# A change to a kernel

A Trainium2 kernel in raw Bass. Each change is traced through the code before it is run; then its result is given, and at the end why.

## The inputs

The reference program's inputs, by name, type and shape:

~~~text
L0_attn_x: float32 [2, 2048, 256]
L0_attn_ln1_g: float32 [256]
L0_attn_ln1_b: float32 [256]
L0_attn_in_proj_w: float32 [256, 1024]
L0_attn_conv_w: float32 [512, 1, 4]
L0_attn_conv_b: float32 [512]
L0_attn_x_proj_w: float32 [512, 48]
L0_attn_dt_proj_w: float32 [16, 512]
L0_attn_dt_proj_b: float32 [512]
L0_attn_A_log: float32 [512, 16]
L0_attn_D: float32 [512]
L0_attn_out_proj_w: float32 [512, 256]
L0_attn_ln2_g: float32 [256]
L0_attn_ln2_b: float32 [256]
L0_attn_ffn_w1: float32 [256, 1024]
L0_attn_ffn_b1: float32 [1024]
L0_attn_ffn_w2: float32 [1024, 256]
L0_attn_ffn_b2: float32 [256]
L0_ffn_w_gate: float32 [704, 256]
L0_ffn_w_up: float32 [704, 256]
L0_ffn_w_down: float32 [256, 704]
L1_attn_in_proj_weight: float32 [768, 256]
L1_attn_in_proj_bias: float32 [768]
L1_attn_out_proj_weight: float32 [256, 256]
L1_attn_out_proj_bias: float32 [256]
L1_ffn_qweights: int32 [6, 256, 256]
L1_ffn_scales: float32 [6, 256, 16]
L1_ffn_biases: float32 [6, 256]
L1_ffn_lora_a: float32 [6, 32, 256]
L1_ffn_lora_b: float32 [6, 256, 32]
L1_ffn_ln_gamma: float32 [3, 256]
L1_ffn_ln_beta: float32 [3, 256]
~~~

## The kernel

This version passes the check below. Parts that the changes do not touch are left out, as marked.

~~~python
from contextlib import ExitStack
import numpy as np
import concourse.bass as bass
from concourse import mybir
from concourse.alu_op_type import AluOpType as ALU
F32 = mybir.dt.float32
F32R = mybir.dt.float32r
I32 = mybir.dt.int32
ACT = mybir.ActivationFunctionType
AX = mybir.AxisListType
P = 128
B, L, D = 2, 2048, 256
TC = 128
NC = L // TC
TOK = B * TC
DI, NS, RK, NTAP = 512, 16, 16, 4
DG = DI // P
KD = D // P
FF = 1024
FG = FF // P
IQ = 704
IH = IQ // 2
IK = -(-IQ // P)
IL = IQ - (IK - 1) * P
QB = 16
GR = 88
NGP = IQ // GR
NH, HD = 16, 16
QKV = 3 * D
NLIN, LR = 6, 32
EPS = 1e-5
SEG = TC + 1
XW = NTAP - 1 + TC
MAGIC = 1.5 * 2 ** 22
NUDGE = float(1 - 2.0 ** -24)
TAIL = [("ygT0", "act"), ("ygT1", "act"), ("op", "dve")]
# ... lines 37 to 40 left out
FRONT = [("uT", "act"), ("xi0", "act"), ("xi1", "act"), ("z0", "act"), ("z1", "act"), ("xp", "dve"),
         ("dt0", "act"), ("dt1", "act")]
MID = [("xqT", "act")]
for _j in range(2):
    MID += [(f"g{_j}0", "act"), (f"g{_j}1", "act"), (f"u{_j}0", "dve"), (f"u{_j}1", "dve")]
USES = {"T": TAIL, "F": FRONT, "M": MID}
OWN = {"T": -1, "M": 0, "F": 1}
NBANK = 4
def place_of(group, name):
    names = [n for n, _ in USES[group]]
    at = names.index(name)
    who = USES[group][at][1]
    return at + 1, who, sum(w == who for _, w in USES[group][:at + 1])
def count(group, who=None):
    return sum(who is None or w == who for _, w in USES[group])
PER = dict(
    f_stats=4, f_small=10, f_norm=4, conv_done=4 * DG + 1, xc_ready=2, xd_ready=DG, xp_split=1,
    sp_act=2, sp_pool=2, dtw_ready=3,
    bc_spread=NS, bc_sbuf=NS, decay_ready=NS, drive_ready=2 * NS, scan_done=NS, hc_done=NS,
    carry_saved=NS, y_summed=NS + 1,
# ... lines 61 to 66 left out
def value(chunk, name, k):
    return (chunk + 1) * PER[name] + k
def program(nc, x, ln1_g, ln1_b, in_proj_w, conv_w, conv_b, x_proj_w, dt_proj_w, dt_proj_b, A_log, Dskip,
# ... lines 70 to 72 left out
    with ctx:
        def sb(name, shape, dt=F32, stack=ctx):
            return stack.enter_context(nc.sbuf_tensor(name, shape, dt))
        def sem(name):
            return ctx.enter_context(nc.semaphore(name))
# ... lines 78 to 107 left out
        y_ps = [ctx.enter_context(nc.psum_tensor(f"y_ps{j}", [P, DI], F32)) for j in range(B)]
        bc_ps = [ctx.enter_context(nc.psum_tensor(f"bc_ps{k}", [P, 2, TOK], F32)) for k in range(2)]
        bank = [ctx.enter_context(nc.psum_tensor(f"bank{k}", [P, 512], F32)) for k in range(NBANK)]
        S = {name: sem(name) for name in PER}
# ... lines 112 to 114 left out
        def fp4_dve_scale(v, src, rows, nb, amax, scl, rcp, done, wait):
            v.tensor_reduce(out=amax, in_=src, op=ALU.max, axis=AX.X, apply_absolute_value=True).then_inc(*done)
            wait()
            v.tensor_scalar(scl, amax, 1.0 / 6.0, 1e-12, ALU.mult, ALU.max).then_inc(*done)
            wait()
            v.reciprocal(rcp, scl).then_inc(*done)
            wait()
            v.tensor_scalar(rcp, rcp, NUDGE, None, ALU.mult).then_inc(*done)
# ... lines 123 to 198 left out
                def _(sp):
                    with nc.allow_non_contiguous_dma(reason="vectors laid one element a partition, once"):
                        for dst, src in loads:
                            sp.dma_start(dst, src).then_inc(c_load, 16)
# ... lines 203 to 227 left out
                    def wait_prep():
                        n_prep[0] += 1
                        dve.wait_ge(c_prep, n_prep[0])
# ... lines 231 to 340 left out
        def pool_waits():
            k = carriers[0] % 8
            carriers[0] += 1
            nc.gpsimd.tensor_tensor(idle[:, k:k + 1], zero8[:, 0:1], zero8[:, 1:2], ALU.add)
        def dve_waits():
            k = 8 + carriers[1] % 8
            carriers[1] += 1
            nc.vector.tensor_copy(idle[:, k:k + 1], zero8[:, 0:1])
        def filled(group, chunk, name):
            return S["pe_" + group], value(chunk, "pe_" + group, place_of(group, name)[0])
        def emptied(group, chunk, name):
            _, who, k = place_of(group, name)
            return S[f"{who}_{group}"], value(chunk, f"{who}_{group}", k)
        def bank_order(kind):
            order = []
            for s in range(NS):
                order += [("T", n) for n in PE_SLOT.get(s, []) if kind in ("loop", "last", "after_tail")]
                order += [("F", n) for n in PE_SLOT_F.get(s, []) if kind in ("start", "first", "loop")]
                order += [("M", n) for n in PE_SLOT_M.get(s, []) if kind in ("first", "loop", "last")]
            return order
        PE_SLOT = {1: ["ygT0", "ygT1"], 2: ["op"], 4: ["u2T", "hqT0", "hqT1", "hqT2", "f10", "f11"],
                   5: ["f12", "f13", "dn"], 6: ["f2"], 8: ["xn1T", "b0a"],
                   9: ["qkv0", "qkv1", "qkv2", "qkv3"], 10: ["b0T"], 11: ["b0b"],
                   12: ["ctxT", "h1T", "b1a", "ao"], 13: ["b1T", "b1b"], 14: ["h2T", "b2a"], 15: ["b2T", "b2b"]}
        PE_SLOT_F = {4: ["uT"], 5: ["xi0", "xi1"], 6: ["z0", "z1"], 7: ["xp"], 8: ["dt0", "dt1"]}
        PE_SLOT_M = {13: ["xqT"], 14: ["g00", "g01", "u00", "u01"], 15: ["g10", "g11", "u10", "u11"]}
        BANK = {}
        for kind in ("start", "first", "loop", "last", "after_tail"):
            order = bank_order(kind)
            for n, use in enumerate(order):
                BANK[kind, use] = (n - len(order)) % NBANK
        assert [n for _, n in bank_order("after_tail")] == [n for n, _ in TAIL]
        assert [n for _, n in bank_order("start")] == [n for n, _ in FRONT]
        assert all([n for _, n in bank_order(k)[-4:]] == ["g10", "g11", "u10", "u11"] for k in ("first", "loop", "last"))
        def pe_body(pe, c, p, scan, tail, front, kind):
            t = nc.tensor
            tc, fc, q = c - 1, c + 1, 1 - p
            last_use = {}
            if kind != "start":
                before = "start" if kind == "first" else "loop"
                for g, name in bank_order(before)[-4:]:
                    last_use[BANK[before, (g, name)]] = (g, OWN[g] - 1, name)
            def ranks(group, name, need):
                g, at, n = last_use.get(BANK[kind, (group, name)], (group, None, name))
                last = (at, g, place_of(g, n)[1], place_of(g, n)[2]) if at is not None else None
                ask = (OWN[need[0]], need[0], place_of(*need)[1], place_of(*need)[2]) if need else None
                if last and ask and last[1:3] == ask[1:3]:
                    last = ask = max(last, ask)
                return last, ask
            def needed(group, name, need):
                at, g, who, k = ranks(group, name, need)[1]
                return S[f"{who}_{g}"], value(c + at, f"{who}_{g}", k)
            def bank_free(group, name, need=None):
                last = ranks(group, name, need)[0]
                if last is None:
                    return S["act_" + group], value(c + OWN[group], "act_" + group, 0)
                at, g, who, k = last
                return S[f"{who}_{g}"], value(c + at, f"{who}_{g}", k)
            def next_bank(group, name):
                k = BANK[kind, (group, name)]
                last_use[k] = (group, OWN[group], name)
                return bank[k]
            def turn(dst, pieces, group):
                for n, src in enumerate(pieces):
                    rows = src.shape[1]
                    last = t.transpose(dst[0:rows, n * P:(n + 1) * P], src, ident[:, :])
                last.then_inc(S["pe_" + group], 1)
            def tokens(dst, lhs, rhs, kp, cols, group):
                for j in range(B):
                    for k in range(kp):
                        last = t.matmul(dst[:, j * cols:(j + 1) * cols], lhs(k, j), rhs(k),
                                        start=(k == 0 and j == 0), stop=(k == kp - 1), skip_group_check=True)
                last.then_inc(S["pe_" + group], 1)
            def tile_of(buf):
                return lambda k, j: buf[:, k, j * P:(j + 1) * P]
            def tail_use(name):
# ... lines 417 to 426 left out
                    tokens(dst, tile_of(yg_t), lambda k: w_out[:, k, :], DG, D, "T")
# ... lines 428 to 432 left out
                elif name[:2] == "f1":
# ... lines 434 to 437 left out
                    for a in range(2):
                        for k in range(KD):
                            last = t.matmul(dst[:, a * TOK:(a + 1) * TOK],
                                            w_f1[:, k, (2 * m + a) * P:(2 * m + a + 1) * P], op_a[:, k, :],
                                            start=(k == 0 and a == 0), stop=(k == KD - 1), skip_group_check=True)
                    last.then_inc(S["pe_T"], 1)
                elif name == "f2":
# ... lines 445 to 447 left out
                    tokens(dst, tile_of(wide), lambda k: w_f2[:, k, :], FG, D, "T")
# ... lines 449 to 485 left out
                elif name == "ao":
# ... lines 487 to 489 left out
                    tokens(dst, tile_of(prod), lambda k: w_ao[:, k, :], KD, D, "T")
                elif name[0] == "b" and name[2] == "T":
                    blk = int(name[1])
                    pe.wait_ge(S["t_norm"], value(tc, "t_norm", 6 + 2 * blk))
# ... lines 494 to 508 left out
                    tokens(dst, tile_of(op_a if second else op_b), lambda k: w_l[:, 2 * blk + second, k, :], KD, D, "T")
            def front_use(name):
                if name == "uT":
                    pe.wait_ge(S["f_norm"], value(fc, "f_norm", 2))
                    pe.wait_ge(*bank_free("F", name))
                    dst = next_bank("F", name)
                    turn(dst, [xhf[:, j, k * P:(k + 1) * P] for k in range(KD) for j in range(B)], "F")
                elif name[:2] == "xi":
                    m = int(name[2])
                    pe.wait_ge(*needed("F", name, ("F", "uT")))
                    pe.wait_ge(*bank_free("F", name, ("F", "uT")))
                    dst = next_bank("F", name)
                    for a in range(2):
                        for k in range(KD):
                            last = t.matmul(dst[:, a * TOK:(a + 1) * TOK],
                                            w_in[:, k, (2 * m + a) * P:(2 * m + a + 1) * P], u_t[:, k, :],
                                            start=(k == 0 and a == 0), stop=(k == KD - 1), skip_group_check=True)
                    last.then_inc(S["pe_F"], 1)
                elif name[0] == "z":
                    j = int(name[1])
                    pe.wait_ge(*needed("F", name, ("F", "uT")))
                    pe.wait_ge(*bank_free("F", name, ("F", "uT")))
                    dst = next_bank("F", name)
                    for k in range(KD):
                        last = t.matmul(dst[:, :], u_t[:, k, j * P:(j + 1) * P], w_in[:, k, DI:2 * DI],
                                        start=(k == 0), stop=(k == KD - 1))
                    last.then_inc(S["pe_F"], 1)
                elif name == "xp":
                    pe.wait_ge(S["xc_ready"], value(fc, "xc_ready", 2))
                    pe.wait_ge(*bank_free("F", name))
# ... lines 539 to 568 left out
            def sum_y(src, first, stop):
                for j in range(B):
                    for g in range(DG):
                        last = t.matmul(y_ps[j][:, g * P:(g + 1) * P], src(g, j), ident[:, :],
                                        start=(first and g == 0), stop=stop, is_transpose=IS_T, skip_group_check=True)
                last.then_inc(S["y_summed"], 1)
            def broadcast(chunk, par, n):
                pe.wait_ge(S["bc_sbuf"], value(chunk, "bc_sbuf", n - 1))
                for k, r in enumerate((n, NS + n)):
                    last = t.matmul(bc_ps[n % 2][:, k, :], pick[:, r:r + 1].to_broadcast([64, P]), bc[par][:, :],
                                    start=(k == 0), stop=True, skip_group_check=True)
                last.then_inc(S["bc_spread"], 1)
            for s in range(NS):
                if tail and s == 0:
                    pe.wait_ge(S["hc_done"], value(tc, "hc_done", NS))
                    sum_y(lambda g, j: decay[(NS - 1) % 4][:, g * B + j, 1:SEG], False, True)
                if scan and s == 1:
                    pe.wait_ge(S["xd_ready"], value(c, "xd_ready", DG))
                    pe.wait_ge(S["yg_ready"], value(c - 1, "yg_ready", 2))
                    sum_y(lambda g, j: xd[:, g, j * P:(j + 1) * P], True, False)
                if scan and s:
                    pe.wait_ge(S["hc_done"], value(c, "hc_done", s))
                    sum_y(lambda g, j: decay[(s - 1) % 4][:, g * B + j, 1:SEG], False, False)
                if scan and s + 2 < NS:
                    broadcast(c, p, s + 2)
                if front and s >= NS - 2:
                    if s == NS - 2:
                        pe.wait_ge(*emptied("F", fc, "xp"))
                    broadcast(fc, q, s + 2 - NS)
                if tail:
                    for name in PE_SLOT.get(s, []):
                        tail_use(name)
                if front:
                    for name in PE_SLOT_F.get(s, []):
                        front_use(name)
                if scan:
                    for name in PE_SLOT_M.get(s, []):
                        mid_use(name)
        def act_body(act, c, p, scan, tail, front, kind):
            a_ = nc.scalar
            tc, fc, q = c - 1, c + 1, 1 - p
            def two(dst, src, func, scale, bias, group):
                for k in range(2):
                    last = a_.activation(dst(k), src[:, k * TOK:(k + 1) * TOK], func, scale=scale(k), bias=bias(k))
                last.then_inc(S["act_" + group], 1)
            def norm(dst, src, mv_sm, sem_, scale, bias, inc):
                for j in range(B):
                    a_.activation(dst[:, j, :], src[:, j, :], ACT.Identity, scale=mv_sm[:, scale, j:j + 1],
                                  bias=mv_sm[:, bias, j:j + 1]).then_inc(S[inc], 1)
            def state(chunk, par, n):
                act.wait_ge(S["bc_spread"], value(chunk, "bc_spread", n + 1))
                act.wait_ge(S["drive_ready"], value(chunk, "drive_ready", 2 * (n - 1)))
                act.wait_ge(S["hc_done"], value(chunk, "hc_done", n - 1))
                a_.activation(bc_sb[n % 2][:, :, :], bc_ps[n % 2][:, :, :], ACT.Copy).then_inc(S["bc_sbuf"], 1)
                if n >= 4:
                    act.wait_ge(S["y_summed"], value(chunk, "y_summed", n - 2))
                else:
                    act.wait_ge(S["y_summed"], value(chunk - 1, "y_summed", NS + n - 2))
                for g in range(DG):
                    last = a_.activation(decay[n % 4][:, g * B:(g + 1) * B, 1:SEG],
                                         dt[par][:, g, :].rearrange("p (b t) -> p b t", b=B), ACT.Exp,
                                         scale=aneg[:, g, n:n + 1])
                last.then_inc(S["decay_ready"], 1)
            NORMS = (4, 8, 10, 13, 15)
            def save_carry(chunk, n):
                act.wait_ge(S["scan_done"], value(chunk, "scan_done", n + 1))
                a_.activation(carry[:, n, :], drive[n % 2][:, :, SEG - 1], ACT.Copy).then_inc(S["carry_saved"], 1)
            for s in range(NS):
                if tail and s in NORMS:
                    n = NORMS.index(s)
                    act.wait_ge(S["t_small"], value(tc, "t_small", 4 * (n + 1)))
                    if n == 1:
                        norm(h, x1, t_sm, None, 1, 3, "t_norm")
                    else:
                        norm(xht, s0, t_sm, None, 1, 3, "t_norm")
                if scan and s + 1 < NS:
                    state(c, p, s + 1)
                if front and s == NS - 1:
                    act.wait_ge(S["dtw_ready"], value(fc, "dtw_ready", 3))
                    state(fc, q, 0)
                if scan and s:
                    save_carry(c, s - 1)
                if scan and tail and s == 0:
                    save_carry(c - 1, NS - 1)
                if tail:
                    if s == 1:
                        for m in range(2):
                            act.wait_ge(*filled("T", tc, f"ygT{m}"))
                            b_ = bank[BANK[kind, ("T", f"ygT{m}")]]
                            a_.activation(yg_t[:, 2 * m:2 * m + 2, :].rearrange("p a n -> p (a n)"), b_[:, :],
                                               ACT.Copy).then_inc(S["act_T"], 1)
                    if s == 4:
                        act.wait_ge(*filled("T", tc, "u2T"))
                        b_ = bank[BANK[kind, ("T", "u2T")]]
                        two(lambda k: op_a[:, k, :], b_, ACT.Identity, lambda k: g2c[:, k:k + 1],
                            lambda k: b2c[:, k:k + 1], "T")
                    if s == 4:
# ... lines 666 to 697 left out
                            a_.activation(sd[:, 4 + k, :], sd[:, row, :], ACT.Exp, scale=sign * HD ** -0.5)\
                                .then_inc(S["attn_exp"], 1)
                    if s == 12:
                        act.wait_ge(*filled("T", tc, "ctxT"))
                        b_ = bank[BANK[kind, ("T", "ctxT")]]
                        a_.activation(prod[:, :, :].rearrange("p a n -> p (a n)"), b_[:, :], ACT.Copy).then_inc(S["act_T"], 1)
                    for blk, s_t in ((1, 13), (2, 15)):
                        if s == s_t:
                            act.wait_ge(*filled("T", tc, f"b{blk}T"))
                            b_ = bank[BANK[kind, ("T", f"b{blk}T")]]
                            two(lambda k: op_a[:, k, :], b_, ACT.Gelu, lambda k: lgc[:, blk, k:k + 1],
                                lambda k: lbc[:, blk, k:k + 1], "T")
                    if s in (12, 14):
                        act.wait_ge(*filled("T", tc, f"h{(s - 10) // 2}T"))
                        b_ = bank[BANK[kind, ("T", f"h{(s - 10) // 2}T")]]
                        a_.activation(op_b[:, :, :].rearrange("p a n -> p (a n)"), b_[:, :], ACT.Copy).then_inc(S["act_T"], 1)
                if front:
                    if s == 3:
                        if kind != "start":
                            act.wait_ge(*emptied("T", tc, "op"))
                        act.wait_ge(S["f_small"], value(fc, "f_small", 10))
                        act.wait_ge(S["x_loaded"], value(fc, "x_loaded", 16))
                        act.wait_ge(S["pe_F"], value(fc - 1, "pe_F", place_of("F", "uT")[0]))
                        norm(xhf, x_t, f_sm, None, 5, 7, "f_norm")
                        norm(xn[q], x_t, f_sm, None, 1, 6, "f_norm")
                    if s == 4:
                        act.wait_ge(*filled("F", fc, "uT"))
                        b_ = bank[BANK[kind, ("F", "uT")]]
                        two(lambda k: u_t[:, k, :], b_, ACT.Identity, lambda k: g1c[:, k:k + 1],
                            lambda k: b1c[:, k:k + 1], "F")
                    if s == 5:
                        for m in range(2):
                            act.wait_ge(*filled("F", fc, f"xi{m}"))
                            b_ = bank[BANK[kind, ("F", f"xi{m}")]]
                            act.wait_ge(S["conv_done"], value(fc - 1, "conv_done", 4 * DG + 1))
                            a_.activation(xi[:, 2 * m:2 * m + 2, :, NTAP - 1:XW].rearrange("p a b t -> p (a b) t"),
                                               b_[:, :].rearrange("p (a t) -> p a t", t=TC), ACT.Copy).then_inc(S["act_F"], 1)
                    if s == 6:
                        for j in range(B):
                            act.wait_ge(*filled("F", fc, f"z{j}"))
                            b_ = bank[BANK[kind, ("F", f"z{j}")]]
                            if kind != "start":
                                act.wait_ge(S["yg_ready"], value(tc, "yg_ready", 2))
                            a_.activation(sz[q][:, j, :], b_[:, :], ACT.Silu).then_inc(S["act_F"], 1)
                    if s == 7:
                        act.wait_ge(S["conv_done"], value(fc, "conv_done", 4 * DG))
                        for m in range(2):
                            a_.activation(xc[:, 2 * m:2 * m + 2, :], xc[:, 2 * m:2 * m + 2, :], ACT.Silu)\
                                .then_inc(S["xc_ready"], 1)
                    if s == 8:
                        act.wait_ge(*filled("F", fc, "xp"))
                        b_ = bank[BANK[kind, ("F", "xp")]]
                        act.wait_ge(S["bc_spread"], value(c - 1, "bc_spread", NS))
                        a_.activation(bc[q][:, :], b_[0:64, 0:TOK], ACT.Copy)
                        a_.activation(dtl[64:80, :], b_[64:80, 0:TOK], ACT.Copy).then_inc(S["xp_split"], 1)
                    if s == 9:
                        act.wait_ge(S["decay_ready"], value(c - 1, "decay_ready", NS))
                        for m in range(2):
                            act.wait_ge(*filled("F", fc, f"dt{m}"))
                            b_ = bank[BANK[kind, ("F", f"dt{m}")]]
                            if m == 0 and tail:
                                act.wait_ge(S["pe_T"], value(tc, "pe_T", place_of("T", "f2")[0]))
                            for k in range(2):
                                g = 2 * m + k
                                a_.activation(tmp_l[:, g, :], b_[:, k * TOK:(k + 1) * TOK], ACT.Abs, bias=dtb[:, g:g + 1])
                                last = a_.activation(dt[q][:, g, :], b_[:, k * TOK:(k + 1) * TOK], ACT.Relu,
                                                     bias=dtb[:, g:g + 1])
                            last.then_inc(S["act_F"], 1)
                        act.wait_ge(*emptied("F", fc, "dt1"))
                        act.wait_ge(S["drive_ready"], value(c - 1, "drive_ready", 2 * NS))
                        a_.activation(wx[q][:, :, :], tmp_l, ACT.Exp, scale=-1.0).then_inc(S["sp_act"], 1)
                        act.wait_ge(S["sp_act"], value(fc, "sp_act", 1))
                        a_.activation(tmp_l, wx[q][:, :, :], ACT.Ln, bias=1.0).then_inc(S["sp_act"], 1)
                if scan and s == 13:
                    act.wait_ge(*filled("M", c, "xqT"))
                    b_ = bank[BANK[kind, ("M", "xqT")]]
                    a_.activation(u_t[:, :, :].rearrange("p a n -> p (a n)"), b_[:, :], ACT.Copy)\
                        .then_inc(S["act_M"], 1)
                if scan and s in (14, 15):
                    j = s - 14
                    for half in range(2):
                        act.wait_ge(*filled("M", c, f"g{j}{half}"))
                        b_ = bank[BANK[kind, ("M", f"g{j}{half}")]]
                        a_.activation(hq[:, j, half * IH:(half + 1) * IH], b_[:, 0:IH], ACT.Silu)\
                            .then_inc(S["act_M"], 1)
            if tail:
                act.wait_ge(*emptied("T", tc, "b2b"))
                a_.activation(gate[:, :, :], h[:, :, :], ACT.Silu).then_inc(S["gate_ready"], 1)
        def pool_body(pool, c, p, scan, tail, front, kind):
            g_ = nc.gpsimd
            tc, fc, q = c - 1, c + 1, 1 - p
            def drive_state(chunk, par, n):
                pool.wait_ge(S["bc_sbuf"], value(chunk, "bc_sbuf", n + 1))
                pool.wait_ge(S["hc_done"], value(chunk, "hc_done", n - 1))
                pool.wait_ge(S["carry_saved"], value(chunk, "carry_saved", n - 1))
                d = drive[n % 2]
                g_.tensor_tensor(d[:, :, 0], carry[:, n, :], zero8[:, :], ALU.add).then_inc(S["drive_ready"], 1)
                g_.tensor_tensor(d[:, :, 1:SEG].rearrange("p (g b) t -> p g b t", b=B),
                                 wx[par][:, :, :].rearrange("p g (b t) -> p g b t", b=B),
                                 bc_sb[n % 2][:, 0, :].rearrange("p (b t) -> p b t", b=B)[:, None, :, :]
                                 .to_broadcast([P, DG, B, TC]), ALU.mult).then_inc(S["drive_ready"], 1)
            def blocks(buf, lo, n):
                return buf[:, lo:lo + n, None].to_broadcast([P, n, QB])
            def scale_in(chunk, src, dst, nb, dve_at):
                pool.wait_ge(S["quant_dve"], value(chunk, "quant_dve", dve_at))
                g_.tensor_tensor(dst, src, blocks(rcp, 0, nb), ALU.mult).then_inc(S["quant_pool"], 1)
            def scale_out(chunk, src, dst, nb, dve_at):
                pool.wait_ge(S["quant_dve"], value(chunk, "quant_dve", dve_at))
                g_.tensor_tensor(dst, src, blocks(scl, 0, nb), ALU.mult).then_inc(S["quant_pool"], 1)
            def small_norm(base, stats_at):
                def link(ins):
                    ins.then_inc(S["t_small"], 1)
                pool.wait_ge(S["t_stats"], value(tc, "t_stats", stats_at))
                pool.wait_ge(S["t_norm"], value(tc, "t_norm", max(0, stats_at // 2 - 2)))
                link(g_.tensor_tensor(t_sm[:, 0, :], t_mv[:, :, 1], epsc[:, :], ALU.add))
                pool.wait_ge(S["t_small"], value(tc, "t_small", base + 1))
                link(g_.tensor_tensor(t_sm[:, 1, :], t_sm[:, 0, :], mhalf[:, :], ALU.pow))
                pool.wait_ge(S["t_small"], value(tc, "t_small", base + 2))
                link(g_.tensor_tensor(t_sm[:, 2, :], t_mv[:, :, 0], t_sm[:, 1, :], ALU.mult))
                pool.wait_ge(S["t_small"], value(tc, "t_small", base + 3))
                link(g_.tensor_tensor(t_sm[:, 3, :], t_sm[:, 2, :], mone[:, :], ALU.mult))
            for s in range(NS):
                if tail and s in (3, 7, 9, 12, 14):
                    n = (3, 7, 9, 12, 14).index(s)
                    small_norm(4 * n, 4 * (n + 1))
                if scan and s + 1 < NS:
                    drive_state(c, p, s + 1)
                if front and s == NS - 1:
                    pool.wait_ge(S["dtw_ready"], value(fc, "dtw_ready", 3))
                    drive_state(fc, q, 0)
                if tail:
                    if s == 3:
                        pool.wait_ge(*emptied("T", tc, "op"))
                        g_.tensor_tensor(s0b[:, :, :], s0[:, :, :], b_f2[:, None, :].to_broadcast([P, B, D]),
                                         ALU.add).then_inc(S["s_bias"], 1)
                    if s in (0, 2):
                        j = s // 2
                        if j == 0:
                            pool.wait_ge(*filled("M", tc, "xqT"))
                        scale_in(tc, hq[:, j, :].rearrange("p (s b) -> p s b", b=QB),
                                 q1.rearrange("p (s b) -> p s b", b=QB), IQ // QB, 8 * (j + 1) + 4)
                    if s in (1, 3):
                        j = (s - 1) // 2
                        scale_out(tc, q1.rearrange("p (s b) -> p s b", b=QB),
                                  hq[:, j, :].rearrange("p (s b) -> p s b", b=QB), IQ // QB, 8 * (j + 1) + 8)
                    if s == 9:
                        pool.wait_ge(S["t_norm"], value(tc, "t_norm", 4))
                        g_.tensor_tensor(hb[:, :, :], h[:, :, :], b_l[:, 1, None, :].to_broadcast([P, B, D]),
                                         ALU.add).then_inc(S["h_bias"], 1)
                        pool.wait_ge(*emptied("T", tc, "qkv3"))
                        pool.wait_ge(*filled("T", tc, "hqT2"))
                        for part, dst in ((1, kd_), (2, vd_)):
                            pv = [lin[:, j, :].rearrange("p (h c d) -> p h c d", c=3, d=HD)[:, :, part, :] for j in range(B)]
                            g_.tensor_tensor(dst.rearrange("p (h d) -> p h d", d=HD), pv[0], pv[1],
                                             ALU.subtract).then_inc(S["kv_diff"], 1)
                    if s in (12, 14):
                        blk = (s - 10) // 2
                        pool.wait_ge(*emptied("T", tc, f"b{blk - 1}b"))
                        g_.tensor_tensor(hb[:, :, :], h[:, :, :], b_l[:, 2 * blk + 1, None, :].to_broadcast([P, B, D]),
                                         ALU.add).then_inc(S["h_bias"], 1)
                if front:
                    if s == 2:
                        pool.wait_ge(S["f_stats"], value(fc, "f_stats", 4))
                        pool.wait_ge(S["f_norm"], value(fc - 1, "f_norm", 4))
                        mean, var = f_mv[:, :, 0], f_mv[:, :, 1]
                        r = [f_sm[:, k, :] for k in range(8)]
                        steps = [
                            lambda: g_.tensor_tensor(r[0], var, epsc[:, :], ALU.add),
                            lambda: g_.tensor_tensor(r[1], r[0], mhalf[:, :], ALU.pow),
                            lambda: g_.tensor_tensor(r[2], r[1], r[1], ALU.mult),
                            lambda: g_.tensor_tensor(r[3], var, r[2], ALU.mult),
                            lambda: g_.tensor_tensor(r[0], r[3], epsc[:, :], ALU.add),
                            lambda: g_.tensor_tensor(r[4], r[0], mhalf[:, :], ALU.pow),
                            lambda: g_.tensor_tensor(r[5], r[1], r[4], ALU.mult),
                            lambda: g_.tensor_tensor(r[3], mean, r[1], ALU.mult),
                            lambda: g_.tensor_tensor(r[6], r[3], mone[:, :], ALU.mult),
                            lambda: g_.tensor_tensor(r[7], r[6], r[4], ALU.mult),
                        ]
                        for k, step in enumerate(steps):
                            if k:
                                pool.wait_ge(S["f_small"], value(fc, "f_small", k))
                            step().then_inc(S["f_small"], 1)
                    if s == 8:
                        pool.wait_ge(S["xc_ready"], value(fc, "xc_ready", 2))
                        pool.wait_ge(S["y_summed"], value(fc - 1, "y_summed", 1))
                        pool_waits()
                        for g in range(DG):
                            g_.tensor_scalar(xd[:, g, :], xc[:, g, :], dsk[:, g:g + 1], None, ALU.mult)\
                                .then_inc(S["xd_ready"], 1)
                    if s == 10:
                        pool.wait_ge(S["sp_act"], value(fc, "sp_act", 1))
                        pool_waits()
                        g_.tensor_scalar(tmp_u, wx[q][:, :, :], 1.0, -1.0, ALU.add, ALU.add).then_inc(S["sp_pool"], 1)
                        pool.wait_ge(S["sp_pool"], value(fc, "sp_pool", 1))
                        g_.tensor_tensor(tmp_u, wx[q][:, :, :], tmp_u, ALU.subtract).then_inc(S["sp_pool"], 1)
                if scan and s == 12:
                    if tail:
                        pool.wait_ge(S["attn_dve"], value(tc, "attn_dve", 12))
                    scale_in(c, xn[p][:, :, :].rearrange("p j (s b) -> p (j s) b", b=QB),
                             q1[:, 0:B * D].rearrange("p (s b) -> p s b", b=QB), B * D // QB, 4)
                if scan and s == 13:
                    qv = q1[:, 0:B * D].rearrange("p (s b) -> p s b", b=QB)
                    scale_out(c, qv, qv, B * D // QB, 8)
        def dve_body(dve, c, p, scan, tail, front, kind):
            v = nc.vector
            tc, fc, q = c - 1, c + 1, 1 - p
            def scan_state(n):
# ... lines 905 to 916 left out
            def stats(src, st, mv, sem_, chunk, base):
                for j in range(B):
                    v.bn_stats(st[:, j, :], src[:, j, :]).then_inc(S[sem_], 1)
                dve.wait_ge(S[sem_], value(chunk, sem_, base + 2))
                dve_waits()
                for j in range(B):
                    v.bn_aggr(mv[:, j, :], st[:, j, :]).then_inc(S[sem_], 1)
            def quant_scale(chunk, src, nb, base):
                n = [base]
                def wait():
                    n[0] += 1
                    dve.wait_ge(S["quant_dve"], value(chunk, "quant_dve", n[0]))
                fp4_dve_scale(v, src, P, nb, amax[:, 0:nb], scl[:, 0:nb], rcp[:, 0:nb], (S["quant_dve"], 1), wait)
            def quant_round(chunk, cols, base, pool_at):
                a, m = q1[:, 0:cols], q2[:, 0:cols]
                dve.wait_ge(S["quant_pool"], value(chunk, "quant_pool", pool_at))
                v.tensor_scalar(m.bitcast(I32), a.bitcast(I32), 0x7F800000, None, ALU.bitwise_and)\
                    .then_inc(S["quant_dve"], 1)
                dve.wait_ge(S["quant_dve"], value(chunk, "quant_dve", base + 1))
                v.tensor_scalar(m, m, 1.0, MAGIC, ALU.max, ALU.mult).then_inc(S["quant_dve"], 1)
                dve.wait_ge(S["quant_dve"], value(chunk, "quant_dve", base + 2))
                v.tensor_tensor(a, a, m, ALU.add).then_inc(S["quant_dve"], 1)
                dve.wait_ge(S["quant_dve"], value(chunk, "quant_dve", base + 3))
                v.tensor_tensor(a, a, m, ALU.subtract).then_inc(S["quant_dve"], 1)
            def head(buf, j, part):
                return buf[:, j, :].rearrange("p (h c d) -> p h c d", c=3, d=HD)[:, :, part, :]
            def up_times_gate(chunk, j, of):
                for half in range(2):
                    dve.wait_ge(*filled("M", chunk, f"u{j}{half}"))
                    dve.wait_ge(*emptied("M", chunk, f"g{j}{half}"))
                    hs = hq[:, j, half * IH:(half + 1) * IH]
                    v.tensor_tensor(hs, hs, bank[BANK[of, ("M", f"u{j}{half}")]][:, 0:IH], ALU.mult)\
                        .then_inc(S["dve_M"], 1)
            def tail_slot(s):
                if s == 0:
                    dve.wait_ge(S["y_summed"], value(tc, "y_summed", NS + 1))
                    dve.wait_ge(S["act_F"], value(tc, "act_F", place_of("F", "z1")[2]))
                    dve.wait_ge(S["dtw_ready"], value(c if scan else tc, "dtw_ready", 3))
                    for j in range(B):
                        v.tensor_tensor(yg[:, j, :], y_ps[j][:, :], sz[q][:, j, :], ALU.mult).then_inc(S["yg_ready"], 1)
                    up_times_gate(tc, 1, "loop")
                if s == 2:
                    dve.wait_ge(*filled("T", tc, "op"))
                    b_ = bank[BANK[kind, ("T", "op")]]
                    v.tensor_tensor(s0[:, :, :].rearrange("p j d -> p (j d)"), b_[:, :],
                                         xn[q][:, :, :].rearrange("p j d -> p (j d)"), ALU.add).then_inc(S["dve_T"], 1)
                    dve.wait_ge(*emptied("T", tc, "op"))
                    stats(s0, t_st, t_mv, "t_stats", tc, 0)
                if s in (0, 2):
                    j = s // 2
                    dve.wait_ge(*emptied("M", tc, f"u{j}1"))
                    dve.wait_ge(S["quant_pool"], value(tc, "quant_pool", 2 + 2 * j))
                    quant_scale(tc, hq[:, j, :].rearrange("p (s b) -> p s b", b=QB), IQ // QB, 8 * (j + 1))
# ... lines 970 to 972 left out
                if s == 7:
# ... lines 974 to 978 left out
                    v.tensor_tensor(fl(s0), b_[:, :], fl(s0b), ALU.add).then_inc(S["dve_T"], 1)
                    dve.wait_ge(*emptied("T", tc, "f2"))
                    dve.wait_ge(*emptied("T", tc, "dn"))
                    v.tensor_tensor(s0[:, :, :], s0[:, :, :], gate[:, :, :], ALU.mult).then_inc(S["x1_ready"], 1)
                    dve.wait_ge(S["x1_ready"], value(tc, "x1_ready", 1))
# ... lines 984 to 987 left out
                if s == 9:
# ... lines 989 to 991 left out
                    v.tensor_tensor(s0[:, :, :], b_[:, :].rearrange("p (j d) -> p j d", j=B),
                                         b_l[:, 0, None, :].to_broadcast([P, B, D]), ALU.add).then_inc(S["dve_T"], 1)
                    dve.wait_ge(*emptied("T", tc, "b0a"))
                    stats(s0, t_st, t_mv, "t_stats", tc, 8)
                if s == 9:
# ... lines 997 to 1031 left out
                for blk, s_a, s_b in ((0, None, 11), (1, 12, 14), (2, 14, 15)):
# ... lines 1033 to 1035 left out
                        dve.wait_ge(S["h_bias"], value(tc, "h_bias", blk + 1))
                        v.tensor_tensor(h[:, :, :].rearrange("p j d -> p (j d)"), b_[:, :],
                                             hb[:, :, :].rearrange("p j d -> p (j d)"), ALU.add).then_inc(S["dve_T"], 1)
                    if s == s_a:
                        dve.wait_ge(*filled("T", tc, f"b{blk}a"))
                        b_ = bank[BANK[kind, ("T", f"b{blk}a")]]
                        v.tensor_tensor(s0[:, :, :], b_[:, :].rearrange("p (j d) -> p j d", j=B),
                                             b_l[:, 2 * blk, None, :].to_broadcast([P, B, D]), ALU.add).then_inc(S["dve_T"], 1)
                        dve.wait_ge(*emptied("T", tc, f"b{blk}a"))
                        stats(s0, t_st, t_mv, "t_stats", tc, 8 + 4 * blk)
                if s == 12:
                    dve.wait_ge(*filled("T", tc, "ao"))
                    b_ = bank[BANK[kind, ("T", "ao")]]
                    dve.wait_ge(S["stored"], value(tc - 1, "stored", 16))
                    v.tensor_tensor(s1[:, :, :], b_[:, :].rearrange("p (j d) -> p j d", j=B),
                                         b_ao[:, None, :].to_broadcast([P, B, D]), ALU.add).then_inc(S["dve_T"], 1)
            def front_slot(s):
                if s == 1:
                    dve.wait_ge(S["x_loaded"], value(fc, "x_loaded", 16))
                    stats(x_t, f_st, f_mv, "f_stats", fc, 0)
                if s == 6:
                    dve.wait_ge(*emptied("F", fc, "xi1"))
                    dve.wait_ge(S["xd_ready"], value(fc - 1, "xd_ready", DG))
                    for tap in range(NTAP - 1, -1, -1):
                        for g in range(DG):
                            k = 4 * (NTAP - 1 - tap) + g
                            src = xi[:, g, :, tap:tap + TC]
                            dst = xc[:, g, :].rearrange("p (b t) -> p b t", b=B)
                            if tap == NTAP - 1:
                                v.tensor_scalar(dst, src, cw[:, g, tap:tap + 1], cb[:, g:g + 1], ALU.mult, ALU.add)\
                                    .then_inc(S["conv_done"], 1)
                            else:
                                dve.wait_ge(S["conv_done"], value(fc, "conv_done", k - 3))
                                v.scalar_tensor_tensor(out=dst, in0=src, scalar=cw[:, g, tap:tap + 1], in1=dst,
                                                       op0=ALU.mult, op1=ALU.add).then_inc(S["conv_done"], 1)
                    dve.wait_ge(S["conv_done"], value(fc, "conv_done", 4 * DG))
                    v.tensor_copy(xi[:, :, :, 0:NTAP - 1].rearrange("p g b t -> p (g b) t"),
                                  xi[:, :, :, TC:XW].rearrange("p g b t -> p (g b) t")).then_inc(S["conv_done"], 1)
                if s == 8:
                    dve.wait_ge(*filled("F", fc, "xp"))
                    b_ = bank[BANK[kind, ("F", "xp")]]
                    dve.wait_ge(S["xp_split"], value(fc, "xp_split", 1))
                    v.tensor_tensor(bc[q][32:64, :], b_[32:64, 0:TOK], bc[q][32:64, :].bitcast(F32), ALU.subtract).then_inc(S["dve_F"], 1)
                if s == 10:
                    dve.wait_ge(S["sp_act"], value(fc, "sp_act", 2))
                    v.tensor_tensor(dt[q][:, :, :], dt[q][:, :, :], tmp_l, ALU.add).then_inc(S["dtw_ready"], 1)
                    dve.wait_ge(S["sp_pool"], value(fc, "sp_pool", 2))
                    dve.wait_ge(S["dtw_ready"], value(fc, "dtw_ready", 1))
                    v.tensor_tensor(dt[q][:, :, :], dt[q][:, :, :], tmp_u, ALU.add).then_inc(S["dtw_ready"], 1)
                    dve.wait_ge(S["dtw_ready"], value(fc, "dtw_ready", 2))
                    v.tensor_tensor(wx[q][:, :, :], dt[q][:, :, :], xc[:, :, :], ALU.mult).then_inc(S["dtw_ready"], 1)
            def mid_slot(s):
                if s == 11:
                    dve.wait_ge(S["quant_pool"], value(tc, "quant_pool", 6))
                    quant_scale(c, xn[p][:, :, :].rearrange("p j (s b) -> p (j s) b", b=QB), B * D // QB, 0)
                if s == 12:
                    quant_round(c, B * D, 4, 1)
                if s == 15:
                    up_times_gate(c, 0, kind)
            for s in range(NS):
                if scan:
                    scan_state(s)
                if tail:
                    tail_slot(s)
                if front:
                    front_slot(s)
                if scan:
                    mid_slot(s)
            if tail:
                dve.wait_ge(S["gate_ready"], value(tc, "gate_ready", 1))
                v.tensor_tensor(s1[:, :, :], s1[:, :, :], gate[:, :, :], ALU.mult).then_inc(S["final_ready"], 1)
                dve.wait_ge(S["final_ready"], value(tc, "final_ready", 1))
                v.tensor_tensor(s1[:, :, :], s1[:, :, :], x1[:, :, :], ALU.add).then_inc(S["final_ready"], 1)
        def sp_body(sp, c, p, scan, tail, front, kind):
            tc, fc, q = c - 1, c + 1, 1 - p
            if tail:
                sp.wait_ge(S["final_ready"], value(tc - 1, "final_ready", 2))
                sp.dma_start(x1[:, :, :], xv[tc]).then_inc(S["x_again"], 16)
            if front:
                sp.wait_ge(S["f_norm"], value(fc - 1, "f_norm", 4))
                sp.dma_start(x_t[:, :, :], xv[fc]).then_inc(S["x_loaded"], 16)
            if tail:
                sp.wait_ge(S["final_ready"], value(tc, "final_ready", 2))
                sp.dma_start(ov[tc], s1[:, :, :]).then_inc(S["stored"], 16)
        def chunks(eng, body):
            body(eng, -1, 1, False, False, True, "start")
            body(eng, 0, 0, True, False, True, "first")
            with eng.Fori(1, NC - 2, 2) as c:
                body(eng, c, 1, True, True, True, "loop")
                body(eng, c + 1, 0, True, True, True, "loop")
            body(eng, NC - 1, 1, True, True, False, "last")
            body(eng, NC, 0, False, True, False, "after_tail")
        with nc.Block() as block:
            @block.sync
            def _(sp):
                chunks(sp, sp_body)
                sp.wait_ge(S["stored"], value(NC - 1, "stored", 16))
            @block.gpsimd
            def _(pool):
                nc.gpsimd.memset(carry[:, :, :], 0.0).then_inc(c_done, 1)
                pool.wait_ge(c_done, 7)
                chunks(pool, pool_body)
            @block.scalar
            def _(act):
                chunks(act, act_body)
            @block.tensor
            def _(pe):
                chunks(pe, pe_body)
            @block.vector
            def _(dve):
                for k in range(4):
                    nc.vector.memset(decay[k][:, :, 0], 0.0).then_inc(c_prep, 1)
                nc.vector.memset(xi[:, :, :, 0:NTAP - 1].rearrange("p g b t -> p (g b) t"), 0.0).then_inc(c_prep, 1)
                dve.wait_ge(c_prep, 6 * 3 + 5 + 5)
                chunks(dve, dve_body)
IS_T = True
_INS = ['L0_attn_x', 'L0_attn_ln1_g', 'L0_attn_ln1_b', 'L0_attn_in_proj_w', 'L0_attn_conv_w', 'L0_attn_conv_b',
# ... lines 1153 to 1158 left out
def kernel(**inputs):
# ... lines 1160 to 1163 left out
    for name in _INS:
        a = np.ascontiguousarray(inputs[name])
        arrays[f"in_{name}_dram"] = a
        args.append(nc.dram_tensor(f"in_{name}_dram", a.shape, mybir.dt.from_np(a.dtype), kind="ExternalInput").ap())
    o = nc.dram_tensor("out_0_dram", (B, L, D), F32, kind="ExternalOutput").ap()
# ... lines 1169 to 1172 left out
~~~

## The check

Each version is built for the chip and then run in the instruction-level simulator with its race detector on. The run must end, and the outputs must be finite and agree with the reference within bounds. A version can fail by a data race, a semaphore race, a deadlock, NaN or inf, wrong values, a read of memory that it has not written, or a refusal by the build. The simulator fills memory that was never written with NaN and refuses most reads of bytes that still belong to an earlier tile.

## Change 1, to the kernel above

~~~diff
--- before.py
+++ after.py
@@ -362,7 +362,7 @@
                    5: ["f12", "f13", "dn"], 6: ["f2"], 8: ["xn1T", "b0a"],
                    9: ["qkv0", "qkv1", "qkv2", "qkv3"], 10: ["b0T"], 11: ["b0b"],
                    12: ["ctxT", "h1T", "b1a", "ao"], 13: ["b1T", "b1b"], 14: ["h2T", "b2a"], 15: ["b2T", "b2b"]}
-        PE_SLOT_F = {4: ["uT"], 5: ["xi0", "xi1"], 6: ["z0", "z1"], 7: ["xp"], 8: ["dt0", "dt1"]}
+        PE_SLOT_F = {3: ["uT"], 4: ["xi0", "xi1"], 5: ["z0", "z1"], 7: ["xp"], 8: ["dt0", "dt1"]}
         PE_SLOT_M = {13: ["xqT"], 14: ["g00", "g01", "u00", "u01"], 15: ["g10", "g11", "u10", "u11"]}
         BANK = {}
         for kind in ("start", "first", "loop", "last", "after_tail"):
@@ -817,14 +817,14 @@
                 pool.wait_ge(S["t_small"], value(tc, "t_small", base + 3))
                 link(g_.tensor_tensor(t_sm[:, 3, :], t_sm[:, 2, :], mone[:, :], ALU.mult))
             for s in range(NS):
-                if tail and s in (3, 7, 9, 12, 14):
-                    n = (3, 7, 9, 12, 14).index(s)
-                    small_norm(4 * n, 4 * (n + 1))
                 if scan and s + 1 < NS:
                     drive_state(c, p, s + 1)
                 if front and s == NS - 1:
                     pool.wait_ge(S["dtw_ready"], value(fc, "dtw_ready", 3))
                     drive_state(fc, q, 0)
+                if tail and s in (3, 7, 9, 12, 14):
+                    n = (3, 7, 9, 12, 14).index(s)
+                    small_norm(4 * n, 4 * (n + 1))
                 if tail:
                     if s == 3:
                         pool.wait_ge(*emptied("T", tc, "op"))
~~~

### Trace

1. The diff, hunk by hunk.
   - `PE_SLOT_F`: `uT` moves from slot 4 to 3, `xi0`/`xi1` from 5 to 4, `z0`/`z1` from 6 to 5. `bank_order` and so `BANK` change, along with PE's order and the previous user found by `bank_free`. ACT, Pool and DVE slots are unchanged.
   - Pool: the `small_norm` block moves below `drive_state` in the same slot. It touches `t_sm`, `t_small` and `drive_ready`. No wait is removed.

2. Pool order. At s=3, `drive_state(c, p, 4)` now runs first. It waits `bc_sbuf` 5 (ACT `state(4)`, s=3), `hc_done` 3 and `carry_saved` 3 (ACT `save_carry(c, 2)`, s=3). Does ACT at s≤3 need `t_small` 4? `NORMS = (4, 8, 10, 13, 15)` first asks at s=4, so no. At s=14, `drive_state(15)` needs ACT's `state(15)` and `save_carry(13)`, both in ACT slot 14, while `t_small` 20 is asked at ACT s=15. At s=12, `t_small` 16 is asked at s=13. No cycle comes from this hunk, and each `small_norm` keeps its `t_stats` and `t_norm` waits.

3. `uT` at PE slot 3: is its input there? PE waits `f_norm` 2. ACT at s=3 first runs `state(c, p, 4)`, needing `bc_spread` 5 (PE `broadcast` 4, slot 2), then `save_carry`, then waits `op` emptied (DVE s=2), `f_small` 10 (Pool s=2), `x_loaded` and the previous `uT`. None needs PE beyond slot 3's `broadcast(5)`, which is issued before `uT`. The wait closes.

4. New bank order for "loop": `ygT0, ygT1, op, uT, u2T, hqT0, hqT1, hqT2, f10, f11, xi0, xi1, f12, f13, dn, z0, z1, f2, xp, xn1T, ...`. With four banks each use follows the one four places earlier. `uT` follows last chunk's `u11`, emptied by DVE's `up_times_gate(tc, 1, "loop")` at s=0. Then `u2T` follows `ygT0`, `hqT0` follows `ygT1`, `hqT1` follows `op`, and `hqT2` follows `uT`. Previously `uT` came after `f11`, so no slot-4 tail use depended on it.

5. Who empties `uT`? FRONT says `("uT", "act")`, and `two(lambda k: u_t[:, k, :], ...)` under `if front:` / `if s == 4:` increments `act_F`. In ACT's program this stands below every tail block of slot 4. Tail `s == 4` first waits `filled("T", tc, "u2T")`, which as far as banks go PE can meet, because `u2T` only needs `ygT0`'s bank. A second tail `if s == 4:` then opens, with its body left out.

6. Who empties `hqT0..2`? The body of `tail_use` and the TAIL rows for these names are left out. GpSimd cannot access PSUM, as the Trainium skill's PSUM page states, so it is ACT or DVE. DVE's only unprinted lines between slot 2 and slot 7 are 970 to 972, three lines, where the printed code needs the `quant_round` calls for `hq`. `dn` is a PE use of slot 5, consumed by DVE at s=7, so its transposed operand must be copied out earlier. That points to ACT, and the second `s == 4` block is the place after `u2T`.

7. Run c=1. PE slot 3 issues `uT` into, say, bank k. In slot 4 PE issues `u2T`, `hqT0`, `hqT1`, then for `hqT2` its bank-free wait is `act_F` count 1 of chunk fc. ACT at s=4 handles `u2T`, then the tail's second block. If it waits for `hqT2` (or `f10`, `f11`, which PE issues later still), that fill comes after PE's wait for `act_F`, and `act_F` is incremented only after that block. ACT waits on `pe_T`, PE waits on `act_F`. ScalarE's queue is strict FIFO, so the later `uT` copy cannot overtake. No other engine increments `act_F` in its chunk body. Only a block stopping at `hqT1` would escape.

8. Earlier kinds. "start" and "first" have no tail, so the cycle cannot form there: in "start" `uT, xi0, xi1, z0` take fresh banks, `z1` follows `uT`, already emptied at ACT s=4. The first exposure is the loop's first trip.

9. Remaining places. `dn` follows `xi0`, emptied by ACT at front s=5, after any tail work of that slot on `f12`/`f13`, which PE issued before `dn`. `z0` follows `xi1`, `z1` follows `f12`, `xp` follows `dn`, emptied by DVE at s=7. `u_t` is still written at ACT s=4, ordered before `xi` by `needed("F", name, ("F", "uT"))`. The closing assert on the last four uses still holds.

10. Weighing. The Pool hunk is harmless. The moved `uT` makes `hqT2` depend on a copy ACT places after its slot-4 tail work, a circular wait on the first looped chunk whatever the timing. The wait inside the omitted block is inferred, not printed. The forecast is a hang.

Verdict before the run: it deadlocks (chance of passing: 14 in 100).

### Result

The version deadlocked.

~~~text
DeadlockException: Deadlock detected!
simulate(): machine quiescent with 15 timeline(s) still parked — deadlock:
  Core 0: ACT waits for PE, PE waits for ACT.
  The program has branches, so an instruction said to be still to come may never run.
  Core 0: ACT is stuck at I-2069 (Activation, kernel.py:673): pe_T (Sem135) is 37 and must be >= 38. PE I-3685 (Matmult, kernel.py:406) adds 1 on each pass of its loop, and PE is stuck in that loop at I-3806; 123 more instructions would add to it.
  Core 0: PE is stuck at I-3806 (Matmult, kernel.py:458): act_F (Sem142) is 21 and must be >= 22. ACT I-2087 (Activation, kernel.py:612) would add 1, but comes 11 instructions after I-2069, where ACT is stuck; 13 more instructions would add to it.
  Core 0: PL is stuck at I-842 (EventSemaphore, just before kernel.py:794): bc_sbuf 
~~~

## Trying a fix

Step 7 found it. ACT wants `pe_T` 38 = 31 + 7, the fill of `hqT2` for chunk 0. PE wants `act_F` 22 = 3·7 + 1, the `uT` copy for chunk 2, eleven instructions behind ACT's wait. That copy must precede ACT's slot-4 tail work.

~~~diff
--- before.py
+++ after.py
@@ -721,5 +721,5 @@
                         norm(xhf, x_t, f_sm, None, 5, 7, "f_norm")
                         norm(xn[q], x_t, f_sm, None, 1, 6, "f_norm")
-                    if s == 4:
+                    if s == 3:
                         act.wait_ge(*filled("F", fc, "uT"))
                         b_ = bank[BANK[kind, ("F", "uT")]]
~~~

ACT now empties `uT` in slot 3, after the norms that PE's `uT` waits for, so `hqT2` finds its bank free. PE reaches that fill without anything that ACT does after its wait for `hqT2`, and the counts keep their order. The earlier write of `u_t` still follows the old `g` and `u` matmuls through PE's order. The new bank order also makes `dn` follow `xi0` and `z1` follow `f12`; left-out ACT lines there are the remaining risk. Chance of passing: 87 in 100.

The patched version passed the check.

The patched version passed, so the circle is gone and no later deadlock shows; it was not run on a chip. The patch cures the fault and keeps both hunks, though the Pool hunk was not tested alone. With it ACT waits for `uT`'s fill before `state(c, p, 5)`. "must precede ACT's slot-4 tail work" is too strong: preceding the wait for `hqT2` would break this circle.

## Why change 1 failed

A bank rotation is safe only if the engine that empties a use does so, in its own program, before it waits, directly or through another engine, for the use that inherits the bank or for a use that PE issues after that one. The rule comes from the code and the message. Before the change `hqT2` followed `op`, which DVE empties at s=2. A chip would hang too: the Trainium skill's TensorE page gives ScalarE a strict FIFO, and TensorE only pulls LDWEIGHTS ahead.

The trace in hindsight. Step 7 decided it, and the run bore it out on the first looped trip.

Step 6 is false in "DVE's only unprinted lines between slot 2 and slot 7 are 970 to 972": the body of `scan_state`, run every slot, is left out too (lines 905 to 916). Its inference that ACT copies `hqT0` to `hqT2`, and step 7's that ACT waits there for `hqT2`, rested on left-out lines; I-2069 settles the wait.

Step 9's "emptied by DVE at s=7" and step 6's "consumed by DVE at s=7", both said of `dn`, are unsupported: the row of `dn` and lines 974 to 978 are not printed, and the printed wait on `emptied("T", tc, "dn")` after the one on `f2` would add nothing if DVE emptied both. The bank order of step 4, the Pool counts of step 2 and which use follows which in step 9 recount correctly. No second fault was named, and the patched version showed none.

To carry over. When a use moves in a rotating bank order, recompute which later use inherits its bank, and check that the engine emptying it does so in its own program before any wait, direct or through another engine, for that later use or for a use issued after it.
